# A change to a kernel

A Trainium2 kernel in raw Bass. Each change is traced through the code before it is run; then its result is given, and at the end why.

## The inputs

The reference program's inputs, by name, type and shape:

~~~text
x: float32 [32, 64, 128]
ctx_1024: float32 [32, 64, 128]
L0_xattn_Wq: float32 [128, 128]
L0_xattn_bq: float32 [128]
L0_xattn_Wk: float32 [128, 128]
L0_xattn_bk: float32 [128]
L0_xattn_Wv: float32 [128, 128]
L0_xattn_bv: float32 [128]
L0_xattn_Wo: float32 [128, 128]
L0_xattn_bo: float32 [128]
L0_ffn_router_w: float32 [8, 128]
L0_ffn_router_b: float32 [8]
L0_ffn_w1: float32 [8, 512, 128]
L0_ffn_b1: float32 [8, 512]
L0_ffn_w2: float32 [8, 128, 512]
L0_ffn_b2: float32 [8, 128]
L0_ffn_ln_w: float32 [128]
L0_ffn_ln_b: float32 [128]
~~~

## The kernel

This version passes the check below.

~~~python
from contextlib import ExitStack
import concourse.bass as bass
from concourse import mybir
ALU = mybir.AluOpType
ACT = mybir.ActivationFunctionType
AX = mybir.AxisListType
F32 = mybir.dt.float32
F16 = mybir.dt.float16
BF16 = mybir.dt.bfloat16
P = 128
D = 128
HEADS = 16
HD = D // HEADS
BATCH, SEQ = 32, 64
TOKENS = BATCH * SEQ
PAIRS = TOKENS // P
SLOTS = 3
STAGES = 4
EXPERTS = 8
FF = 512
FC = FF // P
BLOCKS = TOKENS // 512
BT = 512 // P
EPS_OUT = 1e-12
WARM = 10
CHUNK = 4
SCALE = float(HD) ** -0.5
EPS_IN = 1e-5
def attention(nc, x1, w_hi, w_lo, x, ctxT, w4, consts, bo, w_ffn):
    with ExitStack() as stack:
        def sb(name, shape, dt=F32):
            return stack.enter_context(nc.sbuf_tensor(name, shape, dt))
        def pb(name, shape, dt=F32):
            return stack.enter_context(nc.psum_tensor(name, shape, dt))
        def sem(name):
            return stack.enter_context(nc.semaphore(name))
        x_sb = sb("x_sb", [P, PAIRS, D])
        x_res = sb("x_res", [P, PAIRS, D])
        w_raw = sb("w_raw", [P, 2 * EXPERTS, 512])
        ctx_sb = [sb(f"ctx{i}", [P, P]) for i in range(SLOTS)]
        w = sb("w", [P, 4, D])
        cst = sb("cst", [P, P + 11])
        id32, mh, mm, b_col = cst[:, 0:P], cst[:, P:P + 4], cst[:, P + 4:P + 8], cst[:, P + 8:P + 11]
        bq_s = sb("bq_s", [P, 1])
        bo_row = sb("bo_row", [P, D])
        bv_mat = sb("bv_mat", [P, P])
        bvo = sb("bvo", [P, D])
        id16 = sb("id16", [P, P], F16)
        sel = sb("sel", [P, 4, 4, 96], F16)
        stats = sb("stats", [P, PAIRS, 6])
        mv = sb("mv", [P, PAIRS, 2])
        half = sb("half", [P, PAIRS])
        veps = sb("veps", [P, PAIRS])
        rstd = sb("rstd", [P, PAIRS])
        nmr = sb("nmr", [P, PAIRS])
        nmean = sb("nmean", [P, PAIRS])
        xh = [sb(f"xh{i}", [P, D]) for i in range(SLOTS)]
        xr = [sb(f"xr{i}", [P, D]) for i in range(SLOTS)]
        cols = [sb(f"cols{i}", [P, 2, P]) for i in range(SLOTS)]
        qk = [sb(f"qk{i}", [P, 2, P]) for i in range(SLOTS)]
        qk_hi = [sb(f"qk_hi{i}", [P, 2, P], F16) for i in range(SLOTS)]
        qk_lo = [sb(f"qk_lo{i}", [P, 2, P], F16) for i in range(SLOTS)]
        kbd = [sb(f"kbd{i}", [P, 4, P], F16) for i in range(SLOTS)]
        q_stack = [sb(f"q_stack{i}", [P, 4, P], F16) for i in range(SLOTS)]
        k_stack = [sb(f"k_stack{i}", [P, 4, P], F16) for i in range(SLOTS)]
        qbd = [sb(f"qbd{i}", [P, 4, 4, P], F16) for i in range(SLOTS)]
        vbd = [sb(f"vbd{i}", [P, 2, 8, 17]) for i in range(SLOTS)]
        nmax = [sb(f"nmax{i}", [P, 4, 32], F16) for i in range(SLOTS)]
        pT = [sb(f"pT{i}", [P, 4, 256]) for i in range(SLOTS)]
        rden = [sb(f"rden{i}", [P, 8, 2]) for i in range(SLOTS)]
        att = [sb(f"att{i}", [P, 8, 2, HD]) for i in range(SLOTS)]
        psS = pb("psS", [P, 2, 512])
        psT = pb("psT", [P, 2, 512])
        psR = [pb("psRq", [P, 4, P]), pb("psRk", [P, 4, P])]
        psA = pb("psA", [P, 512])
        psV = pb("psV", [P, 512])
        act_warm = sb("act_warm", [P, 1])
        warm = sb("warm", [P, 512], BF16)
        warm_ready = sem("warm_ready")
        x_in = [sem(f"x_in{c}") for c in range(PAIRS // CHUNK)]
        wraw_in = [sem(f"wraw_in{i}") for i in range(4)]
        hi_split = sem("hi_split")
        lo_split = sem("lo_split")
        ctx_in = sem("ctx_in")
        w_in = sem("w_in")
        c_in = sem("c_in")
        const_ready = sem("const_ready")
        pool_const = sem("pool_const")
        stats_raw = sem("stats_raw")
        stats_ready = sem("stats_ready")
        rs = sem("rs")
        bvo_ps = sem("bvo_ps")
        bvo_sb = sem("bvo_sb")
        res_ready = sem("res_ready")
        xh_ready = sem("xh_ready")
        xr_ready = sem("xr_ready")
        colsT = sem("colsT")
        cols_sb = sem("cols_sb")
        qkv_ps = sem("qkv_ps")
        qkv_sb = sem("qkv_sb")
        bd_ready = sem("bd_ready")
        s_ps = sem("s_ps")
        max_ready = sem("max_ready")
        mT_ps = sem("mT_ps")
        rep_ps = sem("rep_ps")
        rep_sb = sem("rep_sb")
        mT_sb = sem("mT_sb")
        qbd_ready = sem("qbd_ready")
        hi_ready = sem("hi_ready")
        t_ps = sem("t_ps")
        exp_ready = sem("exp_ready")
        pv_ps = sem("pv_ps")
        rden_ready = sem("rden_ready")
        att_ready = sem("att_ready")
        out_done = sem("out_done")
        x_t = x.rearrange("(t p) d -> p t d", p=P)
        block = stack.enter_context(nc.Block())
        def steps(engine, step):
            for v in range(STAGES):
                step(v, v)
            with engine.Fori(0, (PAIRS - STAGES) // SLOTS) as i:
                for k in range(SLOTS):
                    step(i * SLOTS + (STAGES + k), STAGES + k, True)
            for v in range(PAIRS, PAIRS + STAGES):
                step(v, v)
        def runs(v0, lag, steady):
            return steady or 0 <= v0 - lag < PAIRS
        @block.sync
        def _(sp):
            sp.dma_start(x_sb[:, 0:CHUNK, :], x_t[:, 0:CHUNK, :]).then_inc(x_in[0], 16)
            sp.dma_start(w[:], w4).then_inc(w_in, 16)
            sp.dma_start(ctx_sb[0][:], ctxT[:, 0:P]).then_inc(ctx_in, 16)
            for c in range(1, PAIRS // CHUNK):
                sp.dma_start(x_sb[:, c * CHUNK:(c + 1) * CHUNK, :],
                             x_t[:, c * CHUNK:(c + 1) * CHUNK, :]).then_inc(x_in[c], 16)
            for v in range(1, PAIRS):
                sp.wait_ge(ctx_in, 16 * v)
                if v >= SLOTS:
                    sp.wait_ge(qkv_ps, v - SLOTS + 1)
                sp.dma_start(ctx_sb[v % SLOTS][:], ctxT[:, v * P:(v + 1) * P]).then_inc(ctx_in, 16)
                if v == 2:
                    for i in range(4):
                        sp.dma_start(w_raw[:, 4 * i:4 * i + 4, :], w_ffn[:, 4 * i:4 * i + 4, :]).then_inc(wraw_in[i], 16)
        @block.gpsimd
        def _(pool):
            g = nc.gpsimd
            g.memset(half[:], -0.5).then_inc(pool_const, 1)
            for i in range(SLOTS):
                g.memset(vbd[i][:], 0.0).then_inc(pool_const, 1)
                g.memset(nmax[i][:], 0.0).then_inc(pool_const, 1)
            pool.wait_ge(pool_const, 1 + 2 * SLOTS)
            for i in range(SLOTS):
                g.memset(k_stack[i][96:P], 1.0).then_inc(pool_const, 1)
            pool.wait_ge(pool_const, 1 + 3 * SLOTS)
            for i in range(SLOTS):
                for b in range(2):
                    g.memset(vbd[i][64 * b:64 * b + 64, b, :, 16:17], 1.0).then_inc(pool_const, 1)
            pool.wait_ge(pool_const, 1 + 5 * SLOTS)
            def rstd_of(c):
                t = slice(c * CHUNK, (c + 1) * CHUNK)
                pool.wait_ge(stats_ready, (c + 1) * CHUNK)
                g.tensor_scalar(veps[:, t], mv[:, t, 1], EPS_IN, 1.0, ALU.add, ALU.mult).then_inc(rs, 1)
                g.tensor_scalar(nmean[:, t], mv[:, t, 0], -1.0, 1.0, ALU.mult, ALU.mult).then_inc(rs, 1)
                pool.wait_ge(rs, 4 * c + 2)
                g.tensor_tensor(rstd[:, t], veps[:, t], half[:, t], ALU.pow).then_inc(rs, 1)
                pool.wait_ge(rs, 4 * c + 3)
                g.tensor_tensor(nmr[:, t], nmean[:, t], rstd[:, t], ALU.mult).then_inc(rs, 1)
                pool.wait_ge(rs, 4 * c + 4)
            def normalise(v, s, reused):
                at = bass.ds(v, 1)
                g.tensor_tensor(xr[s][:], x_sb[:, at, :].rearrange("p a d -> p (a d)"),
                                rstd[:, at].to_broadcast([P, D]), ALU.mult).then_inc(xr_ready, 1)
                if reused:
                    pool.wait_ge(colsT, v - (SLOTS - 1))
                    pool.nop()
                pool.wait_ge(xr_ready, v + 1)
                pool.nop()
                g.tensor_tensor(xh[s][:], xr[s][:], nmr[:, at].to_broadcast([P, D]), ALU.add).then_inc(xh_ready, 1)
            def residual(v):
                at = bass.ds(v, 1)
                g.tensor_tensor(x_res[:, at, :].rearrange("p a d -> p (a d)"),
                                x_sb[:, at, :].rearrange("p a d -> p (a d)"), bvo[:], ALU.add).then_inc(res_ready, 1)
            def low_part(v):
                at = bass.ds(v, 1)
                pool.wait_ge(hi_split, v + 1)
                pool.nop()
                g.tensor_tensor(w_lo[:, at, :].rearrange("p a d -> p (a d)"),
                                w_raw[:, at, :].rearrange("p a d -> p (a d)"),
                                w_hi[:, at, :].rearrange("p a d -> p (a d)"), ALU.subtract).then_inc(lo_split, 1)
            rstd_of(0)
            for v in range(SLOTS):
                normalise(v, v, False)
            for c in range(1, PAIRS // CHUNK):
                rstd_of(c)
            normalise(SLOTS, 0, True)
            pool.wait_ge(bvo_sb, 1)
            with pool.Fori(0, (PAIRS - STAGES) // SLOTS) as i:
                for k in range(SLOTS):
                    residual(i * SLOTS + k)
                    normalise(i * SLOTS + (STAGES + k), (STAGES + k) % SLOTS, True)
                    low_part(i * SLOTS + k)
            for v in range(PAIRS - STAGES, PAIRS):
                residual(v)
                low_part(v)
        @block.vector
        def _(dve):
            v_ = nc.vector
            v_.memset(warm[:], 0.0).then_inc(warm_ready, 1)
            def chunk_stats(c):
                dve.wait_ge(x_in[c], 16)
                for t in range(c * CHUNK, (c + 1) * CHUNK):
                    v_.bn_stats(stats[:, t, :], x_sb[:, t, :]).then_inc(stats_raw, 1)
                for t in range(c * CHUNK, (c + 1) * CHUNK):
                    dve.wait_ge(stats_raw, t + 1)
                    v_.bn_aggr(mv[:, t, :], stats[:, t, :]).then_inc(stats_ready, 1)
            chunk_stats(0)
            dve.wait_ge(c_in, 32)
            v_.tensor_copy(id16[:], id32).then_inc(const_ready, 1)
            v_.memset(sel[:], 0.0).then_inc(const_ready, 1)
            v_.memset(bv_mat[:], 1.0).then_inc(const_ready, 1)
            v_.tensor_scalar(bq_s[:], b_col[:, 0:1], SCALE, None, ALU.mult).then_inc(const_ready, 1)
            dve.wait_ge(const_ready, 4)
            for i, blocks in enumerate(((0, 2), (1,), (0, 1), (2,))):
                for k in blocks:
                    v_.tensor_copy(sel[:, i, :, 32 * k:32 * k + 32],
                                   id16[:].rearrange("p (g c) -> p g c", g=4)).then_inc(const_ready, 1)
            v_.tensor_scalar(bv_mat[:], bv_mat[:], b_col[:, 2:3], None, ALU.mult).then_inc(const_ready, 1)
            dve.wait_ge(bvo_ps, 1)
            v_.tensor_tensor(bvo[:], psV[:, 0:D], bo_row[:], ALU.add).then_inc(bvo_sb, 1)
            for c in range(1, PAIRS // CHUNK):
                chunk_stats(c)
            def step(v, v0, steady=False):
                s = v0 % SLOTS
                s1, s2, s3 = (v0 - 1) % SLOTS, (v0 - 2) % SLOTS, (v0 - 3) % SLOTS
                def largest(h):
                    dve.wait_ge(s_ps, 2 * v - 1 + h)
                    v_.tensor_reduce(nmax[s1][:, 2 * h:2 * h + 2, 0:4],
                                     psS[:, :, 0:256].rearrange("p g (h k) -> p g h k", h=4),
                                     AX.X, ALU.max, negate=True).then_inc(max_ready, 1)
                if runs(v0, 1, steady):
                    largest(0)
                if runs(v0, 2, steady):
                    dve.wait_ge(mT_sb, v - 1)
                    for j in range(4):
                        last = v_.tensor_scalar(qbd[s2][:, :, j, :], q_stack[s2][:], mm[:, j:j + 1], None, ALU.mult)
                    last.then_inc(qbd_ready, 1)
                if runs(v0, 3, steady) or runs(v0, 4, steady):
                    dve.wait_ge(pv_ps, v - 2)
                if runs(v0, 3, steady):
                    pv = psV[:, P:P + 272].rearrange("p (h b c) -> p h b c", h=8, b=2)
                    v_.reciprocal(rden[s3][:], pv[:, :, :, 16]).then_inc(rden_ready, 1)
                if runs(v0, 4, steady):
                    dve.wait_ge(res_ready, v - 3)
                    t = bass.ds(v - 4, 1)
                    v_.tensor_tensor(x1[:, t, :].rearrange("p a d -> p (a d)"), psV[:, 0:D],
                                     x_res[:, t, :].rearrange("p a d -> p (a d)"), ALU.add).then_inc(out_done, 1)
                if runs(v0, 3, steady):
                    dve.wait_ge(rden_ready, v - 2)
                    for h2 in range(2):
                        r = slice(64 * h2, 64 * h2 + 64)
                        for b in range(2):
                            last = v_.tensor_tensor(att[s3][64 * b:64 * b + 64, :, h2, :],
                                                    pv[r, :, b, 8 * h2:8 * h2 + 8],
                                                    rden[s3][r, :, b:b + 1].to_broadcast([64, 8, 8]), ALU.mult)
                    last.then_inc(att_ready, 1)
                if runs(v0, 0, steady):
                    dve.wait_ge(qkv_sb, v + 1)
                    v_.tensor_copy(qk_hi[s][:], qk[s][:]).then_inc(hi_ready, 1)
                    dve.wait_ge(hi_ready, v + 1)
                    v_.tensor_tensor(qk_lo[s][:], qk[s][:], qk_hi[s][:], ALU.subtract)
                    for j in range(4):
                        last = v_.tensor_scalar(kbd[s][:, j, :], qk_hi[s][:, 1, :], mh[:, j:j + 1], None, ALU.mult)
                    last.then_inc(bd_ready, 1)
                if runs(v0, 1, steady):
                    largest(1)
            dve.wait_ge(pool_const, 1 + 5 * SLOTS)
            steps(dve, step)
        @block.scalar
        def _(act):
            a = nc.scalar
            a.dma_start(cst[:], consts).then_inc(c_in, 16)
            a.dma_start(bo_row[:], bo.to_broadcast([P, D])).then_inc(c_in, 16)
            act.wait_ge(pool_const, 1)
            a.activation(act_warm[:], half[:, 0:1], ACT.Exp)
            act.wait_ge(c_in, 32)
            act.wait_ge(const_ready, 11)
            act.wait_ge(pool_const, 1 + 5 * SLOTS)
            for i in range(4):
                act.wait_ge(wraw_in[i], 16)
            def step(v, v0, steady=False):
                s, s1, s2 = v0 % SLOTS, (v0 - 1) % SLOTS, (v0 - 2) % SLOTS
                first, last = runs(v0, 0, steady), runs(v0, 4, steady)
                if first or last:
                    act.wait_ge(colsT, v + 1)
                    c0, c1 = (0 if first else 1), (2 if last else 1)
                    a.copy(cols[s][:, c0:c1, :], psA[:, c0 * P:c1 * P]).then_inc(cols_sb, 1)
                if runs(v0, 1, steady):
                    act.wait_ge(rep_ps, v)
                    a.copy(q_stack[s1][0:96], psR[0][0:96])
                    a.copy(k_stack[s1][0:96], psR[1][0:96]).then_inc(rep_sb, 1)
                if runs(v0, 2, steady):
                    act.wait_ge(mT_ps, v - 1)
                    a.copy(q_stack[s2][96:P], psR[0][96:P].rearrange("p g q -> p (g q)")[:, 0:256].bitcast(F16)
                           .rearrange("p (g q) -> p g q", g=4)).then_inc(mT_sb, 1)
                if first:
                    act.wait_ge(qkv_ps, v + 1)
                    a.activation(qk[s][:, 1, :], psA[:, P:2 * P], ACT.Identity, bias=b_col[:, 1:2])
                    a.activation(qk[s][:, 0, :], psA[:, 0:P], ACT.Identity, bias=bq_s[:, 0:1], scale=SCALE)
                    for b in range(2):
                        r = slice(64 * b, 64 * b + 64)
                        ins = a.copy(vbd[s][r, b, :, 0:16],
                                     psA[r, 2 * P:3 * P].rearrange("p (h c) -> p h c", h=8))
                    ins.then_inc(qkv_sb, 1)
                if runs(v0, 2, steady):
                    act.wait_ge(t_ps, v - 1)
                    a.activation(pT[s2][:].rearrange("p g q -> p (g q)"), psT[:].rearrange("p a q -> p (a q)"),
                                 ACT.Exp).then_inc(exp_ready, 1)
                if runs(v0, 3, steady):
                    at = bass.ds(v - 3, 1)
                    a.copy(w_hi[:, at, :].rearrange("p a d -> p (a d)"),
                           w_raw[:, at, :].rearrange("p a d -> p (a d)")).then_inc(hi_split, 1)
            steps(act, step)
        @block.tensor
        def _(pe):
            t_ = nc.tensor
            pe.wait_ge(warm_ready, 1)
            for _ in range(WARM):
                t_.matmul(psS[:, 0, :], warm[:, 0:P], warm[:], start=True, stop=True)
            pe.wait_ge(w_in, 16)
            pe.wait_ge(const_ready, 11)
            t_.matmul(psV[:, 0:D], bv_mat[:], w[:, 3, :], start=True, stop=True).then_inc(bvo_ps, 1)
            def scores(v, v0, h):
                s1 = (v0 - 1) % SLOTS
                if h == 0:
                    pe.wait_ge(bd_ready, v)
                if v0 > 1 or h:
                    pe.wait_ge(max_ready, 2 * v - 2 + h)
                for gl in range(2):
                    g0 = 32 * (2 * h + gl)
                    for b in range(2):
                        c = slice(64 * b, 64 * b + 64)
                        last = t_.matmul(psS[c, gl, 0:256], qk_hi[s1][g0:g0 + 32, 0, c],
                                         kbd[s1][g0:g0 + 32, :, c], start=True, stop=True)
                last.then_inc(s_ps, 1)
            def step(v, v0, steady=False):
                s, s1, s2, s3, s4 = (v0 % SLOTS, (v0 - 1) % SLOTS, (v0 - 2) % SLOTS, (v0 - 3) % SLOTS,
                                     (v0 - 4) % SLOTS)
                if runs(v0, 0, steady) or runs(v0, 4, steady):
                    if v0 > 0 and runs(v0, 1, steady):
                        pe.wait_ge(qkv_sb, v)
                    if not runs(v0, 1, steady) and v0 > PAIRS:
                        pe.wait_ge(cols_sb, v)
                    if runs(v0, 0, steady):
                        pe.wait_ge(xh_ready, v + 1)
                        last = t_.transpose(psA[:, 0:P], xh[s][:], id32)
                    if runs(v0, 4, steady):
                        pe.wait_ge(att_ready, v - 3)
                        last = t_.transpose(psA[:, P:2 * P], att[s4][:].rearrange("p h b c -> p (h b c)"), id32)
                    last.then_inc(colsT, 1)
                if runs(v0, 1, steady):
                    scores(v, v0, 0)
                    if v0 > 1:
                        pe.wait_ge(rep_sb, v - 1)
                    for i in range(2):
                        for g in range(4):
                            t_.matmul(psR[i][0:96, g, :], sel[:, 2 * i, g, :], qk_hi[s1][:, i, :],
                                      start=True, stop=False)
                            last = t_.matmul(psR[i][0:96, g, :], sel[:, 2 * i + 1, g, :], qk_lo[s1][:, i, :],
                                             start=False, stop=True)
                    last.then_inc(rep_ps, 1)
                if runs(v0, 2, steady):
                    pe.wait_ge(max_ready, 2 * v - 2)
                    if v0 > 2:
                        pe.wait_ge(mT_sb, v - 2)
                    mT = psR[0][96:P].rearrange("p g q -> p (g q)")[:, 0:256].bitcast(F16)
                    for g in range(4):
                        last = t_.transpose(mT[:, P * g:P * g + P], nmax[s2][:, g, :], id16[:])
                    last.then_inc(mT_ps, 1)
                if runs(v0, 3, steady):
                    pe.wait_ge(exp_ready, v - 2)
                    if v0 > 3:
                        pe.wait_ge(att_ready, v - 3)
                    for hp in range(8):
                        last = t_.matmul(psV[:, P + 34 * hp:P + 34 * hp + 34],
                                         pT[s3][:, hp // 2, P * (hp % 2):P * (hp % 2) + P],
                                         vbd[s3][:, :, hp, :], start=True, stop=True)
                if runs(v0, 4, steady):
                    pe.wait_ge(cols_sb, v + 1)
                    last = t_.matmul(psV[:, 0:P], cols[s][:, 1, :], w[:, 3, :], start=True, stop=True)
                if runs(v0, 3, steady) or runs(v0, 4, steady):
                    last.then_inc(pv_ps, 1)
                if runs(v0, 0, steady):
                    pe.wait_ge(cols_sb, v + 1)
                    pe.wait_ge(ctx_in, 16 * v + 16)
                    t_.matmul(psA[:, 0:P], w[:, 0, :], cols[s][:, 0, :], start=True, stop=True)
                    t_.matmul(psA[:, P:2 * P], w[:, 1, :], ctx_sb[s][:], start=True, stop=True)
                    t_.matmul(psA[:, 2 * P:3 * P], ctx_sb[s][:], w[:, 2, :], start=True, stop=True).then_inc(qkv_ps, 1)
                if runs(v0, 1, steady):
                    scores(v, v0, 1)
                if runs(v0, 2, steady):
                    pe.wait_ge(qbd_ready, v - 1)
                    if v0 > 2:
                        pe.wait_ge(exp_ready, v - 2)
                    for g in range(4):
                        for b in range(2):
                            c = slice(64 * b, 64 * b + 64)
                            last = t_.matmul(psT[c, g // 2, 256 * (g % 2):256 * (g % 2) + 256],
                                             k_stack[s2][:, g, c], qbd[s2][:, g, :, c], start=True, stop=True)
                    last.then_inc(t_ps, 1)
            steps(pe, step)
def experts(nc, x1, w_hi, w_lo, rows, cols, b1, b2, out):
    with ExitStack() as stack:
        def sb(name, shape, dt=F32):
            return stack.enter_context(nc.sbuf_tensor(name, shape, dt))
        def pb(name, shape, dt=F32):
            return stack.enter_context(nc.psum_tensor(name, shape, dt))
        def sem(name):
            return stack.enter_context(nc.semaphore(name))
        row_sb = sb("row_sb", [P, 2 * D + 2 * EXPERTS])
        ln_w, ln_b = row_sb[:, 0:D], row_sb[:, D:2 * D]
        r_b, iota = row_sb[:, 2 * D:2 * D + EXPERTS], row_sb[:, 2 * D + EXPERTS:]
        col_sb = sb("col_sb", [P, P + EXPERTS])
        id32, r_w = col_sb[:, 0:P], col_sb[:, P:]
        b1_sb = sb("b1_sb", [P, EXPERTS, FC])
        b1_now = sb("b1_now", [P, FC])
        b2_sb = sb("b2_sb", [EXPERTS, D])
        half = sb("f_half", [P, PAIRS])
        mraw = sb("mraw", [P, PAIRS, 6])
        mv = sb("f_mv", [P, PAIRS, 2])
        veps = sb("f_veps", [P, PAIRS])
        rstd = sb("f_rstd", [P, PAIRS])
        oraw = sb("oraw", [P, PAIRS, 6])
        omv = sb("omv", [P, PAIRS, 2])
        oveps = sb("oveps", [P, PAIRS])
        orstd = sb("orstd", [P, PAIRS])
        acc = sb("acc", [P, PAIRS, D])
        xT = sb("xT", [P, TOKENS])
        xT_hi = sb("xT_hi", [P, TOKENS], F16)
        xT_lo = sb("xT_lo", [P, TOKENS], F16)
        logits = sb("logits", [P, PAIRS, EXPERTS])
        top = sb("top", [P, PAIRS, 8])
        top_i = sb("top_i", [P, PAIRS, 8], mybir.dt.uint32)
        top_f = sb("top_f", [P, PAIRS, 2])
        gap = sb("gap", [P, PAIRS])
        ratio = sb("ratio", [P, PAIRS])
        denom = sb("denom", [P, PAIRS])
        wt = sb("wt", [P, PAIRS, 2])
        one_hot = [sb(f"one_hot{i}", [P, PAIRS, EXPERTS]) for i in range(2)]
        cw = sb("cw", [P, PAIRS, EXPERTS])
        cwT = sb("cwT", [EXPERTS, TOKENS])
        h = [sb(f"h{i}", [P, FC, 512]) for i in range(2)]
        h_hi = [sb(f"h_hi{i}", [P, FC, 512], F16) for i in range(2)]
        h_lo = [sb(f"h_lo{i}", [P, FC, 512], F16) for i in range(2)]
        res = sb("res", [P, BT, D])
        psH = pb("psH", [P, FC, 512])
        psY = pb("psY", [P, 2, BT, D])
        psL = pb("psL", [P, PAIRS, EXPERTS])
        psC = pb("psC", [EXPERTS, 4 * P])
        row_in = sem("row_in")
        col_in = sem("col_in")
        bias_in = sem("bias_in")
        bias_set = sem("bias_set")
        half_set = sem("half_set")
        raw_done = sem("raw_done")
        mv_ready = sem("mv_ready")
        veps_ready = sem("veps_ready")
        rstd_ready = sem("f_rstd_ready")
        x2_ready = sem("x2_ready")
        x2T_ps = sem("x2T_ps")
        xT_ready = sem("xT_ready")
        xhi_ready = sem("xhi_ready")
        xlo_ready = sem("xlo_ready")
        logits_ps = sem("logits_ps")
        route = sem("route")
        gap_ready = sem("gap_ready")
        ratio_ready = sem("ratio_ready")
        cw_ready = sem("cw_ready")
        cwT_ps = sem("cwT_ps")
        cwT_ready = sem("cwT_ready")
        b2_ps = sem("b2_ps")
        b2_used = sem("b2_used")
        h_ps = sem("h_ps")
        gelu_ready = sem("gelu_ready")
        hhi_ready = sem("hhi_ready")
        split_ready = sem("split_ready")
        y_ps = sem("y_ps")
        y_added = sem("y_added")
        oraw_done = sem("oraw_done")
        omv_ready = sem("omv_ready")
        oveps_ready = sem("oveps_ready")
        orstd_ready = sem("orstd_ready")
        fin_done = sem("fin_done")
        x1b_ready = sem("x1b_ready")
        y_out = sem("y_out")
        stored = sem("stored")
        def tile(a, t):
            return a[:, t, :]
        block = stack.enter_context(nc.Block())
        @block.sync
        def _(sp):
            sp.dma_start(col_sb[:], cols).then_inc(col_in, 16)
            sp.dma_start(row_sb[:], rows.to_broadcast([P, 2 * D + 2 * EXPERTS])).then_inc(row_in, 16)
            sp.dma_start(b1_sb[:], b1).then_inc(bias_in, 16)
            sp.dma_start(b2_sb[:], b2).then_inc(bias_in, 16)
            out_t = out.rearrange("(t p) d -> p t d", p=P)
            for k in range(BLOCKS):
                sp.wait_ge(y_out, BT * (k + 1))
                sp.dma_start(out_t[:, BT * k:BT * k + BT, :], x1[:, BT * k:BT * k + BT, :]).then_inc(stored, 16)
            sp.wait_ge(stored, 16 * BLOCKS)
        @block.gpsimd
        def _(pool):
            g = nc.gpsimd
            g.memset(half[:], -0.5).then_inc(half_set, 1)
            for k in range(BLOCKS):
                t = slice(BT * k, BT * k + BT)
                pool.wait_ge(mv_ready, BT * (k + 1))
                g.tensor_scalar(veps[:, t], mv[:, t, 1], EPS_IN, 1.0, ALU.add, ALU.mult).then_inc(veps_ready, 1)
                pool.wait_ge(half_set, 1)
                pool.wait_ge(veps_ready, k + 1)
                g.tensor_tensor(rstd[:, t], veps[:, t], half[:, t], ALU.pow).then_inc(rstd_ready, 1)
            pool.wait_ge(row_in, 16)
            pool.wait_ge(x2_ready, PAIRS)
            for t in range(PAIRS):
                g.tensor_tensor(tile(x1, t), tile(x1, t), ln_b, ALU.add).then_inc(x1b_ready, 1)
            for k in range(BLOCKS):
                t = slice(BT * k, BT * k + BT)
                pool.wait_ge(omv_ready, BT * (k + 1))
                g.tensor_scalar(oveps[:, t], omv[:, t, 1], EPS_OUT, 1.0, ALU.add, ALU.mult).then_inc(oveps_ready, 1)
                pool.wait_ge(oveps_ready, k + 1)
                g.tensor_tensor(orstd[:, t], oveps[:, t], half[:, t], ALU.pow).then_inc(orstd_ready, 1)
        @block.vector
        def _(dve):
            v = nc.vector
            def split_x(k):
                dve.wait_ge(xT_ready, k + 1)
                c = slice(512 * k, 512 * k + 512)
                v.tensor_copy(xT_hi[:, c], xT[:, c]).then_inc(xhi_ready, 1)
                dve.wait_ge(xhi_ready, k + 1)
                v.tensor_tensor(xT_lo[:, c], xT[:, c], xT_hi[:, c], ALU.subtract).then_inc(xlo_ready, 1)
            for t in range(PAIRS):
                v.bn_stats(mraw[:, t, :], tile(x1, t)).then_inc(raw_done, 1)
            for t in range(PAIRS):
                dve.wait_ge(raw_done, t + 1)
                v.bn_aggr(mv[:, t, :], mraw[:, t, :]).then_inc(mv_ready, 1)
            for k in range(BLOCKS):
                dve.wait_ge(rstd_ready, k + 1)
                for t in range(BT * k, BT * k + BT):
                    v.tensor_scalar(tile(acc, t), tile(x1, t), mv[:, t, 0:1], rstd[:, t:t + 1],
                                    ALU.subtract, ALU.mult).then_inc(x2_ready, 1)
                if k:
                    split_x(k - 1)
            split_x(BLOCKS - 1)
            dve.wait_ge(row_in, 16)
            dve.wait_ge(logits_ps, BLOCKS)
            v.tensor_tensor(logits[:], psL[:], r_b.unsqueeze(1).to_broadcast([P, PAIRS, EXPERTS]),
                            ALU.add).then_inc(route, 1)
            dve.wait_ge(route, 1)
            for t in range(PAIRS):
                v.max(top[:, t, :], logits[:, t, :]).then_inc(route, 1)
            for t in range(PAIRS):
                dve.wait_ge(route, 2 + t)
                v.max_index(top_i[:, t, :], top[:, t, :], logits[:, t, :]).then_inc(route, 1)
            n = 1 + 2 * PAIRS
            v.tensor_tensor(gap[:], top[:, :, 1], top[:, :, 0], ALU.subtract).then_inc(gap_ready, 1)
            dve.wait_ge(route, n)
            v.tensor_copy(top_f[:], top_i[:, :, 0:2]).then_inc(route, 1)
            dve.wait_ge(route, n + 1)
            for i in range(2):
                v.tensor_tensor(one_hot[i][:], top_f[:, :, i:i + 1].to_broadcast([P, PAIRS, EXPERTS]),
                                iota.unsqueeze(1).to_broadcast([P, PAIRS, EXPERTS]), ALU.is_equal).then_inc(route, 1)
            dve.wait_ge(ratio_ready, 1)
            v.tensor_scalar(denom[:], ratio[:], 1.0, None, ALU.add).then_inc(route, 1)
            dve.wait_ge(route, n + 4)
            v.reciprocal(wt[:, :, 0], denom[:]).then_inc(route, 1)
            dve.wait_ge(route, n + 5)
            v.tensor_tensor(wt[:, :, 1], wt[:, :, 0], ratio[:], ALU.mult).then_inc(route, 1)
            dve.wait_ge(route, n + 6)
            for i in range(2):
                v.tensor_tensor(one_hot[i][:], one_hot[i][:], wt[:, :, i:i + 1].to_broadcast([P, PAIRS, EXPERTS]),
                                ALU.mult).then_inc(route, 1)
            dve.wait_ge(route, n + 8)
            v.tensor_tensor(cw[:], one_hot[0][:], one_hot[1][:], ALU.add).then_inc(cw_ready, 1)
            for k in range(BLOCKS):
                dve.wait_ge(b2_ps, k + 1)
                v.tensor_tensor(acc[:, BT * k:BT * k + BT, :], acc[:, BT * k:BT * k + BT, :], psY[:, k % 2],
                                ALU.add).then_inc(b2_used, 1)
            def split(item, k):
                for c in range(FC):
                    dve.wait_ge(gelu_ready, item * FC + (c + 1))
                    if k > 1 or not isinstance(item, int) or item > 1:
                        if c == 0:
                            dve.wait_ge(y_ps, item - 1)
                    v.tensor_copy(h_hi[k % 2][:, c, :], h[k % 2][:, c, :]).then_inc(hhi_ready, 1)
                    dve.wait_ge(hhi_ready, item * FC + (c + 1))
                    v.tensor_tensor(h_lo[k % 2][:, c, :], h[k % 2][:, c, :], h_hi[k % 2][:, c, :],
                                    ALU.subtract).then_inc(split_ready, 1)
            def add(item, e, k):
                dve.wait_ge(y_ps, item + 1)
                for t in range(BT * k, BT * k + BT):
                    last = v.scalar_tensor_tensor(tile(acc, t), psY[:, k % 2, t % BT, :],
                                                  cw[:, t, bass.ds(e, 1)], tile(acc, t), ALU.mult, ALU.add)
                last.then_inc(y_added, 1)
            for k in range(BLOCKS):
                split(k, k)
                if k:
                    add(k - 1, 0, k - 1)
                else:
                    dve.wait_ge(b2_used, BLOCKS)
            with dve.Fori(1, EXPERTS) as e:
                for k in range(BLOCKS):
                    split(e * BLOCKS + k, k + 2)
                    dve.wait_ge(y_added, e * BLOCKS + (k - 1))
                    add(e * BLOCKS + (k - 1), e - 1 if k == 0 else e, (k - 1) % BLOCKS)
            add(EXPERTS * BLOCKS - 1, EXPERTS - 1, BLOCKS - 1)
            dve.wait_ge(y_added, EXPERTS * BLOCKS)
            for t in range(PAIRS):
                v.bn_stats(oraw[:, t, :], tile(acc, t)).then_inc(oraw_done, 1)
            for t in range(PAIRS):
                dve.wait_ge(oraw_done, t + 1)
                v.bn_aggr(omv[:, t, :], oraw[:, t, :]).then_inc(omv_ready, 1)
            dve.wait_ge(x1b_ready, PAIRS)
            m = 0
            for k in range(BLOCKS):
                dve.wait_ge(orstd_ready, k + 1)
                for t in range(BT * k, BT * k + BT):
                    v.tensor_scalar(tile(acc, t), tile(acc, t), omv[:, t, 0:1], orstd[:, t:t + 1],
                                    ALU.subtract, ALU.mult).then_inc(fin_done, 1)
                for t in range(BT * k, BT * k + BT):
                    dve.wait_ge(fin_done, 2 * BT * k + t % BT + 1)
                    v.tensor_tensor(tile(acc, t), tile(acc, t), ln_w, ALU.mult).then_inc(fin_done, 1)
                for t in range(BT * k, BT * k + BT):
                    dve.wait_ge(fin_done, 2 * BT * k + BT + t % BT + 1)
                    v.tensor_tensor(tile(x1, t), tile(x1, t), tile(acc, t), ALU.add).then_inc(y_out, 1)
        @block.scalar
        def _(act):
            a = nc.scalar
            for k in range(BLOCKS):
                act.wait_ge(x2T_ps, k + 1)
                a.copy(xT[:, 512 * k:512 * k + 512], psH[:, k, :]).then_inc(xT_ready, 1)
            act.wait_ge(gap_ready, 1)
            a.activation(ratio[:], gap[:], ACT.Exp).then_inc(ratio_ready, 1)
            for k in range(BLOCKS):
                act.wait_ge(cwT_ps, k + 1)
                a.copy(cwT[:, 512 * k:512 * k + 512], psC[:]).then_inc(cwT_ready, 1)
            act.wait_ge(bias_in, 32)
            def gelu(item, e, k, reused):
                if k == 0:
                    if not isinstance(e, int):
                        act.wait_ge(gelu_ready, item * FC)
                    a.copy(b1_now[:], b1_sb[:, bass.ds(e, 1), :].rearrange("p a c -> p (a c)")).then_inc(bias_set, 1)
                    act.wait_ge(bias_set, e + 1)
                for c in range(FC):
                    act.wait_ge(h_ps, item * FC + (c + 1))
                    if reused:
                        act.wait_ge(split_ready, (item - 2) * FC + (c + 1))
                    a.activation(h[k % 2][:, c, :], psH[:, c, :], ACT.Gelu,
                                 bias=b1_now[:, c:c + 1]).then_inc(gelu_ready, 1)
            for k in range(BLOCKS):
                gelu(k, 0, k, k >= 2)
            with act.Fori(1, EXPERTS) as e:
                for k in range(BLOCKS):
                    gelu(e * BLOCKS + k, e, k, True)
        @block.tensor
        def _(pe):
            t_ = nc.tensor
            pe.wait_ge(col_in, 16)
            for k in range(BLOCKS + 1):
                if k < BLOCKS:
                    for t in range(BT * k, BT * k + BT):
                        pe.wait_ge(x2_ready, t + 1)
                        last = t_.transpose(psH[:, k, P * (t % BT):P * (t % BT) + P], tile(acc, t), id32)
                    last.then_inc(x2T_ps, 1)
                if k > 0:
                    pe.wait_ge(xT_ready, k)
                    for t in range(BT * k - BT, BT * k):
                        last = t_.matmul(psL[:, t, :], xT[:, P * t:P * t + P], r_w, start=True, stop=True)
                    last.then_inc(logits_ps, 1)
            pe.wait_ge(cw_ready, 1)
            pe.wait_ge(bias_in, 32)
            for k in range(BLOCKS):
                if k:
                    pe.wait_ge(cwT_ready, k)
                for t in range(BT * k, BT * k + BT):
                    last = t_.transpose(psC[:, P * (t % BT):P * (t % BT) + P], cw[:, t, :], id32)
                last.then_inc(cwT_ps, 1)
                pe.wait_ge(cwT_ready, k + 1)
                if k >= 2:
                    pe.wait_ge(b2_used, k - 1)
                for t in range(BT * k, BT * k + BT):
                    last = t_.matmul(psY[:, k % 2, t % BT, :], cwT[:, P * t:P * t + P], b2_sb[:], start=True, stop=True)
                last.then_inc(b2_ps, 1)
            def hidden(item, e, k, first):
                tok = slice(512 * k, 512 * k + 512)
                for c in range(FC):
                    if not first:
                        pe.wait_ge(gelu_ready, (item - 1) * FC + (c + 1))
                    w1_hi = w_hi[:, bass.ds(2 * e, 1), P * c:P * c + P].rearrange("p a f -> p (a f)")
                    w1_lo = w_lo[:, bass.ds(2 * e, 1), P * c:P * c + P].rearrange("p a f -> p (a f)")
                    t_.matmul(psH[:, c, :], w1_hi, xT_hi[:, tok], start=True, stop=False)
                    t_.matmul(psH[:, c, :], w1_hi, xT_lo[:, tok], start=False, stop=False)
                    t_.matmul(psH[:, c, :], w1_lo, xT_hi[:, tok], start=False, stop=True).then_inc(h_ps, 1)
            def output(item, e, k, reused):
                if reused:
                    pe.wait_ge(y_added, item - 1)
                for t in range(BT):
                    r = slice(P * t, P * t + P)
                    for c in range(FC):
                        if t == 0:
                            pe.wait_ge(split_ready, item * FC + (c + 1))
                        w2_hi = w_hi[:, bass.ds(2 * e + 1, 1), P * c:P * c + P].rearrange("p a f -> p (a f)")
                        w2_lo = w_lo[:, bass.ds(2 * e + 1, 1), P * c:P * c + P].rearrange("p a f -> p (a f)")
                        y = psY[:, k % 2, t, :]
                        t_.matmul(y, h_hi[k % 2][:, c, r], w2_hi, start=c == 0, stop=False)
                        t_.matmul(y, h_hi[k % 2][:, c, r], w2_lo, start=False, stop=False)
                        last = t_.matmul(y, h_lo[k % 2][:, c, r], w2_hi, start=False, stop=c == FC - 1)
                last.then_inc(y_ps, 1)
            pe.wait_ge(xlo_ready, BLOCKS)
            for k in range(BLOCKS):
                hidden(k, 0, k, k == 0)
                if k == 1:
                    pe.wait_ge(b2_used, BLOCKS)
                if k:
                    output(k - 1, 0, k - 1, k > 2)
            with pe.Fori(1, EXPERTS) as e:
                for k in range(BLOCKS):
                    hidden(e * BLOCKS + k, e, k, False)
                    output(e * BLOCKS + (k - 1), e - 1 if k == 0 else e, (k - 1) % BLOCKS, True)
            output(EXPERTS * BLOCKS - 1, EXPERTS - 1, BLOCKS - 1, True)
def xattn_moe_kernel(nc, x, ctxT, w4, consts, bo, w_ffn, rows, cols, b1, b2, out):
    with ExitStack() as stack:
        x1 = stack.enter_context(nc.sbuf_tensor("x1", [P, PAIRS, D], F32))
        w_hi = stack.enter_context(nc.sbuf_tensor("w_hi", [P, 2 * EXPERTS, 512], F16))
        w_lo = stack.enter_context(nc.sbuf_tensor("w_lo", [P, 2 * EXPERTS, 512], F16))
        attention(nc, x1, w_hi, w_lo, x, ctxT, w4, consts, bo, w_ffn)
        experts(nc, x1, w_hi, w_lo, rows, cols, b1, b2, out)
def kernel(**inputs):
    import numpy as np
    import concourse.bacc as bacc
    from concourse.bass_utils import run_bass_kernel_spmd
    d = {name: np.asarray(a) for name, a in inputs.items()}
    att = {name: d["L0_xattn_" + name] for name in ("Wq", "Wk", "Wv", "Wo", "bq", "bk", "bv", "bo")}
    ffn = {name: d["L0_ffn_" + name] for name in
           ("router_w", "router_b", "w1", "b1", "w2", "b2", "ln_w", "ln_b")}
    p = np.arange(P)
    eye = np.eye(P, dtype=np.float32)
    own_group = ((p[:, None] // HD) % 4 == np.arange(4)).astype(np.float32)
    own_row = (np.where(p[:, None] < 96, (p[:, None] // HD) % 4, p[:, None] - 96) == np.arange(4)).astype(np.float32)
    w1 = ffn["w1"].transpose(2, 0, 1)
    w2 = ffn["w2"].transpose(2, 0, 1).reshape(FC, P, EXPERTS, D).transpose(1, 2, 0, 3).reshape(P, EXPERTS, FF)
    arrays = {
        "x_rows": d["x"].reshape(TOKENS, D),
        "ctxT": d["ctx_1024"].reshape(TOKENS, D).T,
        "w4": np.stack([att[name].T for name in ("Wq", "Wk", "Wv", "Wo")], 1),
        "consts": np.concatenate([eye, own_group, own_row] + [att[b].reshape(D, 1) for b in ("bq", "bk", "bv")], 1),
        "bo": att["bo"].reshape(1, D),
        "w_ffn": np.stack([w1, w2], 2).reshape(P, 2 * EXPERTS, FF),
        "rows": np.concatenate([ffn["ln_w"], ffn["ln_b"], ffn["router_b"],
                                np.arange(EXPERTS, dtype=np.float32)]).reshape(1, -1),
        "cols": np.concatenate([eye, ffn["router_w"].T], 1),
        "b1": ffn["b1"].reshape(EXPERTS, FC, P).transpose(2, 0, 1),
        "b2": ffn["b2"],
    }
    arrays = {name: np.ascontiguousarray(a) for name, a in arrays.items()}
    nc = bacc.Bacc("TRN2", target_bir_lowering=False, num_devices=1)
    args = [nc.dram_tensor(name, a.shape, mybir.dt.from_np(a.dtype), kind="ExternalInput").ap()
            for name, a in arrays.items()]
    out = nc.dram_tensor("out", (TOKENS, D), F32, kind="ExternalOutput").ap()
    xattn_moe_kernel(nc, *args, out)
    r = run_bass_kernel_spmd(nc, [arrays], core_ids=[0])
    return r.results[0]["out"].reshape(BATCH, SEQ, D)
~~~

## The check

Each version is built for the chip and then run in the instruction-level simulator with its race detector on. The run must end, and the outputs must be finite and agree with the reference within bounds. A version can fail by a data race, a semaphore race, a deadlock, NaN or inf, wrong values, a read of memory that it has not written, or a refusal by the build. The simulator fills memory that was never written with NaN and refuses most reads of bytes that still belong to an earlier tile.

## Change 1, to the kernel above

~~~diff
--- before.py
+++ after.py
@@ -94,10 +94,14 @@
         res_ready = sem("res_ready")
         xh_ready = sem("xh_ready")
         xr_ready = sem("xr_ready")
-        colsT = sem("colsT")
-        cols_sb = sem("cols_sb")
+        xT_ps = sem("xT_ps")
+        xT_sb = sem("xT_sb")
+        attT_ps = sem("attT_ps")
+        attT_sb = sem("attT_sb")
+        lo_ready = sem("lo_ready")
         qkv_ps = sem("qkv_ps")
-        qkv_sb = sem("qkv_sb")
+        qk_sb = sem("qk_sb")
+        v_sb = sem("v_sb")
         bd_ready = sem("bd_ready")
         s_ps = sem("s_ps")
         max_ready = sem("max_ready")
@@ -171,7 +175,7 @@
                 g.tensor_tensor(xr[s][:], x_sb[:, at, :].rearrange("p a d -> p (a d)"),
                                 rstd[:, at].to_broadcast([P, D]), ALU.mult).then_inc(xr_ready, 1)
                 if reused:
-                    pool.wait_ge(colsT, v - (SLOTS - 1))
+                    pool.wait_ge(xT_ps, v - (SLOTS - 1))
                     pool.nop()
                 pool.wait_ge(xr_ready, v + 1)
                 pool.nop()
@@ -239,11 +243,20 @@
                                      AX.X, ALU.max, negate=True).then_inc(max_ready, 1)
                 if runs(v0, 1, steady):
                     largest(0)
+                if runs(v0, 0, steady):
+                    dve.wait_ge(qk_sb, v + 1)
+                    v_.tensor_copy(qk_hi[s][:], qk[s][:]).then_inc(hi_ready, 1)
                 if runs(v0, 2, steady):
                     dve.wait_ge(mT_sb, v - 1)
                     for j in range(4):
                         last = v_.tensor_scalar(qbd[s2][:, :, j, :], q_stack[s2][:], mm[:, j:j + 1], None, ALU.mult)
                     last.then_inc(qbd_ready, 1)
+                if runs(v0, 0, steady):
+                    dve.wait_ge(hi_ready, v + 1)
+                    v_.tensor_tensor(qk_lo[s][:], qk[s][:], qk_hi[s][:], ALU.subtract).then_inc(lo_ready, 1)
+                    for j in range(4):
+                        last = v_.tensor_scalar(kbd[s][:, j, :], qk_hi[s][:, 1, :], mh[:, j:j + 1], None, ALU.mult)
+                    last.then_inc(bd_ready, 1)
                 if runs(v0, 3, steady) or runs(v0, 4, steady):
                     dve.wait_ge(pv_ps, v - 2)
                 if runs(v0, 3, steady):
@@ -263,14 +276,6 @@
                                                     pv[r, :, b, 8 * h2:8 * h2 + 8],
                                                     rden[s3][r, :, b:b + 1].to_broadcast([64, 8, 8]), ALU.mult)
                     last.then_inc(att_ready, 1)
-                if runs(v0, 0, steady):
-                    dve.wait_ge(qkv_sb, v + 1)
-                    v_.tensor_copy(qk_hi[s][:], qk[s][:]).then_inc(hi_ready, 1)
-                    dve.wait_ge(hi_ready, v + 1)
-                    v_.tensor_tensor(qk_lo[s][:], qk[s][:], qk_hi[s][:], ALU.subtract)
-                    for j in range(4):
-                        last = v_.tensor_scalar(kbd[s][:, j, :], qk_hi[s][:, 1, :], mh[:, j:j + 1], None, ALU.mult)
-                    last.then_inc(bd_ready, 1)
                 if runs(v0, 1, steady):
                     largest(1)
             dve.wait_ge(pool_const, 1 + 5 * SLOTS)
@@ -289,28 +294,33 @@
                 act.wait_ge(wraw_in[i], 16)
             def step(v, v0, steady=False):
                 s, s1, s2 = v0 % SLOTS, (v0 - 1) % SLOTS, (v0 - 2) % SLOTS
-                first, last = runs(v0, 0, steady), runs(v0, 4, steady)
-                if first or last:
-                    act.wait_ge(colsT, v + 1)
-                    c0, c1 = (0 if first else 1), (2 if last else 1)
-                    a.copy(cols[s][:, c0:c1, :], psA[:, c0 * P:c1 * P]).then_inc(cols_sb, 1)
+                if runs(v0, 0, steady):
+                    act.wait_ge(xT_ps, v + 1)
+                    a.copy(cols[s][:, 0, :], psA[:, 0:P]).then_inc(xT_sb, 1)
                 if runs(v0, 1, steady):
                     act.wait_ge(rep_ps, v)
                     a.copy(q_stack[s1][0:96], psR[0][0:96])
                     a.copy(k_stack[s1][0:96], psR[1][0:96]).then_inc(rep_sb, 1)
+                if runs(v0, 0, steady):
+                    act.wait_ge(qkv_ps, v + 1)
+                    a.activation(qk[s][:, 1, :], psA[:, P:2 * P], ACT.Identity, bias=b_col[:, 1:2])
+                    a.activation(qk[s][:, 0, :], psA[:, 0:P], ACT.Identity, bias=bq_s[:, 0:1],
+                                 scale=SCALE).then_inc(qk_sb, 1)
                 if runs(v0, 2, steady):
                     act.wait_ge(mT_ps, v - 1)
                     a.copy(q_stack[s2][96:P], psR[0][96:P].rearrange("p g q -> p (g q)")[:, 0:256].bitcast(F16)
                            .rearrange("p (g q) -> p g q", g=4)).then_inc(mT_sb, 1)
-                if first:
-                    act.wait_ge(qkv_ps, v + 1)
-                    a.activation(qk[s][:, 1, :], psA[:, P:2 * P], ACT.Identity, bias=b_col[:, 1:2])
-                    a.activation(qk[s][:, 0, :], psA[:, 0:P], ACT.Identity, bias=bq_s[:, 0:1], scale=SCALE)
+                if runs(v0, 4, steady):
+                    act.wait_ge(attT_ps, v - 3)
+                    a.copy(cols[(v0 - 4) % SLOTS][:, 1, :], psA[:, 3 * P:4 * P]).then_inc(attT_sb, 1)
+                if runs(v0, 0, steady):
+                    if v0 >= SLOTS:
+                        act.wait_ge(pv_ps, v - 2)
                     for b in range(2):
                         r = slice(64 * b, 64 * b + 64)
                         ins = a.copy(vbd[s][r, b, :, 0:16],
                                      psA[r, 2 * P:3 * P].rearrange("p (h c) -> p h c", h=8))
-                    ins.then_inc(qkv_sb, 1)
+                    ins.then_inc(v_sb, 1)
                 if runs(v0, 2, steady):
                     act.wait_ge(t_ps, v - 1)
                     a.activation(pT[s2][:].rearrange("p g q -> p (g q)"), psT[:].rearrange("p a q -> p (a q)"),
@@ -345,20 +355,13 @@
             def step(v, v0, steady=False):
                 s, s1, s2, s3, s4 = (v0 % SLOTS, (v0 - 1) % SLOTS, (v0 - 2) % SLOTS, (v0 - 3) % SLOTS,
                                      (v0 - 4) % SLOTS)
-                if runs(v0, 0, steady) or runs(v0, 4, steady):
-                    if v0 > 0 and runs(v0, 1, steady):
-                        pe.wait_ge(qkv_sb, v)
-                    if not runs(v0, 1, steady) and v0 > PAIRS:
-                        pe.wait_ge(cols_sb, v)
-                    if runs(v0, 0, steady):
-                        pe.wait_ge(xh_ready, v + 1)
-                        last = t_.transpose(psA[:, 0:P], xh[s][:], id32)
-                    if runs(v0, 4, steady):
-                        pe.wait_ge(att_ready, v - 3)
-                        last = t_.transpose(psA[:, P:2 * P], att[s4][:].rearrange("p h b c -> p (h b c)"), id32)
-                    last.then_inc(colsT, 1)
+                if runs(v0, 0, steady):
+                    if v0 > 0:
+                        pe.wait_ge(v_sb, v)
+                    pe.wait_ge(xh_ready, v + 1)
+                    t_.transpose(psA[:, 0:P], xh[s][:], id32).then_inc(xT_ps, 1)
                 if runs(v0, 1, steady):
-                    scores(v, v0, 0)
+                    pe.wait_ge(lo_ready, v)
                     if v0 > 1:
                         pe.wait_ge(rep_sb, v - 1)
                     for i in range(2):
@@ -368,6 +371,12 @@
                             last = t_.matmul(psR[i][0:96, g, :], sel[:, 2 * i + 1, g, :], qk_lo[s1][:, i, :],
                                              start=False, stop=True)
                     last.then_inc(rep_ps, 1)
+                if runs(v0, 0, steady):
+                    pe.wait_ge(xT_sb, v + 1)
+                    pe.wait_ge(ctx_in, 16 * v + 16)
+                    t_.matmul(psA[:, 0:P], w[:, 0, :], cols[s][:, 0, :], start=True, stop=True)
+                    t_.matmul(psA[:, P:2 * P], w[:, 1, :], ctx_sb[s][:], start=True, stop=True)
+                    t_.matmul(psA[:, 2 * P:3 * P], ctx_sb[s][:], w[:, 2, :], start=True, stop=True).then_inc(qkv_ps, 1)
                 if runs(v0, 2, steady):
                     pe.wait_ge(max_ready, 2 * v - 2)
                     if v0 > 2:
@@ -376,25 +385,29 @@
                     for g in range(4):
                         last = t_.transpose(mT[:, P * g:P * g + P], nmax[s2][:, g, :], id16[:])
                     last.then_inc(mT_ps, 1)
+                if runs(v0, 1, steady):
+                    scores(v, v0, 0)
+                if runs(v0, 4, steady):
+                    pe.wait_ge(att_ready, v - 3)
+                    if runs(v0, 0, steady):
+                        pe.wait_ge(qk_sb, v + 1)
+                    if v0 > 4:
+                        pe.wait_ge(attT_sb, v - 4)
+                    t_.transpose(psA[:, 3 * P:4 * P], att[s4][:].rearrange("p h b c -> p (h b c)"),
+                                 id32).then_inc(attT_ps, 1)
                 if runs(v0, 3, steady):
                     pe.wait_ge(exp_ready, v - 2)
-                    if v0 > 3:
+                    if v0 > 3 and not runs(v0, 4, steady):
                         pe.wait_ge(att_ready, v - 3)
                     for hp in range(8):
                         last = t_.matmul(psV[:, P + 34 * hp:P + 34 * hp + 34],
                                          pT[s3][:, hp // 2, P * (hp % 2):P * (hp % 2) + P],
                                          vbd[s3][:, :, hp, :], start=True, stop=True)
                 if runs(v0, 4, steady):
-                    pe.wait_ge(cols_sb, v + 1)
-                    last = t_.matmul(psV[:, 0:P], cols[s][:, 1, :], w[:, 3, :], start=True, stop=True)
+                    pe.wait_ge(attT_sb, v - 3)
+                    last = t_.matmul(psV[:, 0:P], cols[s4][:, 1, :], w[:, 3, :], start=True, stop=True)
                 if runs(v0, 3, steady) or runs(v0, 4, steady):
                     last.then_inc(pv_ps, 1)
-                if runs(v0, 0, steady):
-                    pe.wait_ge(cols_sb, v + 1)
-                    pe.wait_ge(ctx_in, 16 * v + 16)
-                    t_.matmul(psA[:, 0:P], w[:, 0, :], cols[s][:, 0, :], start=True, stop=True)
-                    t_.matmul(psA[:, P:2 * P], w[:, 1, :], ctx_sb[s][:], start=True, stop=True)
-                    t_.matmul(psA[:, 2 * P:3 * P], ctx_sb[s][:], w[:, 2, :], start=True, stop=True).then_inc(qkv_ps, 1)
                 if runs(v0, 1, steady):
                     scores(v, v0, 1)
                 if runs(v0, 2, steady):
~~~

### Trace

1. The hunks, in the diff's order.
 - Semaphores: `colsT`, `cols_sb`, `qkv_sb` go; `xT_ps`, `xT_sb`, `attT_ps`, `attT_sb`, `lo_ready`, `qk_sb`, `v_sb` come.
 - Pool `normalise`: the reuse wait for `xh[s]` is now on `xT_ps`.
 - Vector: `qk_hi`, `qk_lo` and `kbd` move ahead of the psV work; `lo_ready` is added.
 - Scalar: the two-column `cols` copy becomes one copy per column; the attention column goes to slot `(v0 - 4) % SLOTS` from `psA[:, 3 * P:4 * P]`; the q/k activations move earlier; the `vbd` copy gains a `pv_ps` wait.
 - Tensor: the first transpose waits on `v_sb`; rep precedes the scores; the projections move up; the attention transpose moves to `psA[:, 3 * P:4 * P]`; the `wo` matmul uses `cols[s4]`.

2. Pool hunk. At step v the x transpose raises `xT_ps` to v+1. `xh[s]` for pair v was last read for pair v-3, which gives count v-2, and the wait is `v - (SLOTS - 1)` = v-2. For v=3 it is 1, for v=15 it is 13, and the final count is 16. Every wait is met by the right transpose.

3. Can the new orders deadlock? Middle trip v=7:
 - Tensor: `v_sb` 7, transpose (`xT_ps` 8); `lo_ready` 7, rep (`rep_ps` 7); `xT_sb` 8, projections (`qkv_ps` 8); `max_ready` 12, mT (`mT_ps` 6); scores 0 (`s_ps` 13); `att_ready` 4, `qk_sb` 8, `attT_sb` 3, transpose (`attT_ps` 4); `exp_ready` 5, PV; `attT_sb` 4, wo (`pv_ps` 5); scores 1; `qbd_ready` 6, psT (`t_ps` 6).
 - Scalar: xT copy, rep copies, q/k, mT copy, attT copy, vbd after `pv_ps` 5, exp after `t_ps` 6.
 - Vector: largest(0) at `s_ps` 13, `qk_hi` at `qk_sb` 8, qbd at `mT_sb` 6, qk_lo and kbd, psV work at `pv_ps` 5, largest(1) at `s_ps` 14.
 
 Each wait points at something earlier in this trip or at the previous trip. `exp_ready` 5 comes from scalar trip 6 and `att_ready` 4 from vector trip 6. No cycle forms.
 
 First trips: at v=3 the vbd copy waits for `pv_ps` 1, which tensor trip 3 gives after `exp_ready` 1 from scalar trip 2. At v=4 `attT_ps` reaches 1. In the tail, v=19 raises `pv_ps` to 17 = v-2. The counts agree.

4. Vector buffers. Is `qk_hi[s]` or `kbd[s]` overwritten while scores of pair v-3 still read it? Those scores end in trip v-2; `largest(0)` at v waits for `s_ps` 2v-1, past 2(v-2). At v=15, 29 is past 26. `qk_lo[s]` was read by rep in trip v-2, earlier on the tensor queue. Rep reads `qk_lo[s1]` behind `lo_ready` v. All three close.

5. Scalar targets.
 - `qk[s]` is rewritten after `qkv_ps` v+1, which lies behind `lo_ready` v, so vector trip v-3 has finished its reads.
 - `vbd[s]` was read by PV of pair v-3, now in this same trip, and `act.wait_ge(pv_ps, v - 2)` covers it. `pv_ps` sits on the later wo matmul, and the Trainium skill states that matmuls complete in program order.
 - `cols[(v0-4)%SLOTS][:, 1, :]` was last read by wo in trip v-3; `attT_ps` v-3 comes after it.
 - `q_stack[s1]` of pair v-4 was read by qbd in trip v-2, behind `lo_ready` v.
 
 No byte is overwritten early.

6. Readers of the split counts. PV at v=18 reads `vbd` of pair 15, `v_sb` 16. The tensor queue no longer waits for that number, but `exp_ready` 16 comes from scalar trip 17, after that copy on a strict FIFO queue. wo reads `cols[s4]` behind `attT_sb` v-3, the count given by the copy of that very pair. Both close.

7. Bank psA. `[P, 512]` fp32 is 2 KiB per partition: one bank holds all four column ranges. The Trainium skill's PSUM page says that a TensorE write and a ScalarE read of one bank × quadrant collide even at disjoint columns, so order must hold for the whole bank.
 
 Steady trip v=7: the x transpose waits for `v_sb` 7, after every psA read of scalar trip 6. Projections wait for `xT_sb` 8. The attention transpose waits for `qk_sb` 8, so the q/k reads are done. The attT and vbd reads come after `attT_ps` 4, and the next tensor write is trip 8's transpose behind `v_sb` 8. Ordered for 4 ≤ v ≤ 15; trips 0 to 3 have no attention transpose, and the vbd read is closed by the next `v_sb` wait.

8. Bank psA in the drain. Does trip 16 keep that order? `runs(16, 0)` is false, so the x transpose goes with `pe.wait_ge(v_sb, v)`, and `if runs(v0, 0, steady): pe.wait_ge(qk_sb, v + 1)` is skipped. What remains before `t_.transpose(psA[:, 3 * P:4 * P], ...)` at v=16:
 - `lo_ready` 16: vector trip 15, before its psV work.
 - `rep_sb` 15: scalar trip 15, rep copies.
 - `max_ready` 30: vector trip 15, end.
 - `mT_sb` 14: scalar trip 15, mT copy.
 - `bd_ready` 16: vector trip 15.
 - `att_ready` 13: vector trip 15.
 - `attT_sb` 12: scalar trip 15, attT copy.
 
 Next on the scalar queue after that attT copy, in trip 15, come the two vbd copies that read `psA[r, 2 * P:3 * P]` and raise `v_sb` to 16. None of the listed counts is raised at or after them.

9. Could an indirect path order them? Vector trip 15 waits on `qk_sb` 16, `mT_sb` 14, `pv_ps` 13, `res_ready` 12 and `s_ps`; no wait on `v_sb`. `res_ready` 12 is pool's `residual(11)`, after `low_part(10)`, which needs `hi_split` 11 from scalar trip 13. That is too early. `exp_ready` 14, from scalar trip 15 after the vbd copies, is awaited only at PV of trip 16, which follows the attention transpose. The removed code waited `qkv_sb` 16 here, since `runs(16, 1)` holds.
 
 So the scalar reads of psA columns 256–383, covering all four quadrants over the two halves, and the tensor write of columns 384–511 have no order. Vector work between `pv_ps` 13 and `att_ready` 13 makes an actual overlap unlikely in time, but no semaphore says so.

10. The rest of the drain. At v=17 `attT_sb` 13 follows scalar trip 16's only psA read. Trips 18 and 19 are alike. psV: the attention transpose's `att_ready` v-3 precedes PV and wo, so vector's reads of the bank are done. psR: mT lies in quadrant 3 and rep in quadrants 0 to 2; different quadrants do not collide. psS and psT keep their `max_ready` and `exp_ready` waits.

11. Weighing. Counts, bytes and liveness hold. One fault stands: in trip 16 the attention transpose into psA is not ordered after trip 15's vbd copies out of the same bank, once the `v_sb` wait drops out. The missing order is there on every schedule; the doubt is only whether the detector judges banks by order or by bytes and actual time. Forecast: a data race, as a PSUM bank conflict on psA at the start of the drain.

Verdict before the run: it fails with a data race (chance of passing: 33 in 100).

### Result

The version failed with a data race.

~~~text
PsumBankConflict: PSUM bank conflict (core 0): PE WRITE(psA) and the earlier Activation READ(psA) both use PSUM bank 6, partitions 0-31, and nothing orders them: the earlier instruction is Activation instruction #163 and engine PE is only synchronized with Activation instructions through #162.
Prior Instruction I-805 : ACT TensorCopy wait:S[pv_ps]>=R[Activation_tmp_726] out=[dt.float32@vbd0_set:[[272, 64], [17, 8], [1, 16]]] in=[dt.float32@psA_set+256:[[512, 64], [1, 128]]] 
Current Instruction I-1303 :  PE Matmult wait:S[attT_sb]>=12 out=[dt.float32@psA_set+384:[[512, 128], [1, 128]]] in=[dt.float32@cst_set:[[139, 128], [1, 128]], dt.float32@att0_set:[[128, 128], [1, 128]]] start_tensor_calc=True stop_tensor_calc=True is_transpose=True tile_size=(128, 128) tile_position=(0, 0)  update:S[attT_ps]++1
~~~

## Trying a fix

Step 8 found this fault. The read of `psA_set+256` into `vbd0` is trip 15's copy; the write at `psA_set+384` is trip 16's attention transpose, and its `attT_sb` wait for 12 reaches only the attT copy. Trip 16 needs `v_sb` 16.

~~~diff
--- before.py
+++ after.py
@@ -392,4 +392,6 @@
                     if runs(v0, 0, steady):
                         pe.wait_ge(qk_sb, v + 1)
+                    elif runs(v0, 1, steady):
+                        pe.wait_ge(v_sb, v)
                     if v0 > 4:
                         pe.wait_ge(attT_sb, v - 4)
~~~

The new branch runs only at v=16, where `v_sb` reaches 16 after both `vbd` copies of trip 15. Those copies need `pv_ps` 13, which tensor trip 15 has already raised, so no cycle arises. Trips 17 to 19 read psA only in the attT copy, which `attT_sb` orders. What remains is a fault elsewhere that the first report hid; the other banks and slots recount cleanly. Chance of passing: 90 in 100.

The patched version passed the check.

The run confirms that the order on psA closes the fault and that no second fault shows under the check; the patched version was not run on a chip. It cures rather than quiets: trip 16's transpose now follows the last `vbd` copy. It gives up only the freedom of that transpose to run beside those copies, which the bank rule forbids anyway. Trips 17 to 19 need no like wait.

## Why change 1 failed

The rule is that a TensorE write and a ScalarE read of one PSUM bank × quadrant need an order even when their columns are disjoint; it is in the Trainium skill's PSUM page. Before the change, the condition `runs(v0, 1, steady)` kept the `qkv_sb` wait alive in the first drain trip. The change put its successors under `runs(v0, 0, steady)`, which is false there.

On a chip a real overlap raises `PSUM_COLLISION` and corrupts data. Whether it overlaps is not run: both sides follow `pv_ps` 13, and the transpose also waits behind vector's psV work, so a collision is likely rare.

The trace in hindsight. Steps 8 and 9 decided it, and they hold but for one word of step 9: none of the counts they list orders the transpose after the `vbd` copies of trip 15.

Step 3 lists a wait on `attT_sb` 3 in trip 7. That wait is not there: in the loop trip 7 has `v0` equal to 4, so `if v0 > 4` skips it. The same goes for trips 4, 10 and 13. The slip is harmless, because `v_sb` 7 comes after trip 6's attT copy on the scalar queue.

Step 7's "Ordered for 4 ≤ v ≤ 15" is one trip too wide where it counts the next tensor write: after trip 15's vbd reads that write is trip 16's attention transpose, which is not behind `v_sb` 16. Step 8 finds this.

Step 9's "only" is loose: the psT matmuls of trip 16 wait for `exp_ready` 14 again, but that is also after the attention transpose. Step 11's doubt is settled: the checker judges by bank and by order, not by bytes. Step 9's remark that overlap is unlikely in time stays open for the chip.

The patched version differs only by the new wait, and the trace named no second fault.

To carry over. When a wait is moved under a stage that stops running in the pipeline's drain, list for the first trip without that stage which counts still order each PSUM access after the other engines' last accesses to the same bank and quadrant, disjoint columns included.
